# A change to a kernel

A Trainium2 kernel in raw Bass. Each change is traced through the code before it is run; then its result is given, and at the end why.

## The inputs

The reference program's inputs, by name, type and shape:

~~~text
x: float32 [6250, 128]
src: int32 [206250]
dst: int32 [206250]
edge_attr_48: float32 [206250, 48]
L0_gnn_w_self: float32 [128, 128]
L0_gnn_w_neigh: float32 [128, 128]
L0_gnn_b_neigh: float32 [128]
L1_gnn_Wl: float32 [128, 128]
L1_gnn_bl: float32 [128]
L1_gnn_Wr: float32 [128, 128]
L1_gnn_gn_weight: float32 [128]
L1_gnn_gn_bias: float32 [128]
L1_gnn_mean_scale: float32 [128]
L2_gnn_W: float32 [3, 128, 128]
L2_gnn_att_src: float32 [3, 4, 32]
L2_gnn_att_dst: float32 [3, 4, 32]
L2_gnn_bias: float32 [3, 128]
L3_gnn_u: float32 [64, 16]
L3_gnn_W1: float32 [288, 256]
L3_gnn_b1: float32 [256]
L3_gnn_W2: float32 [256, 128]
L3_gnn_b2: float32 [128]
~~~

## The kernel

This version passes the check below. Parts that the changes do not touch are left out, as marked.

~~~python
from collections import namedtuple
from contextlib import ExitStack
import concourse.bass as bass
from concourse import mybir
P = 128
D = 128
HEADS = 4
HC = D // HEADS
HW = HC + 1
AW = HEADS * HW
ROW = AW + HEADS
LAYERS = 3
EA = 48
# ... lines 14 to 16 left out
GROUP = 32
# ... lines 18 to 21 left out
PARTS = 3
LEAD = 8
BATCH = 4
SCAN_CHUNKS = 4
SCAN = SCAN_CHUNKS * P
STATS_LAYERS = 2
SUB = 2
SUB_SHIFT = 1
UNIT = 16 // SUB
RING = 4 * UNIT
CELL_GROUP = 128 // SUB
PAIR = 2
# ... lines 34 to 36 left out
FAR = -1.0e30
# ... lines 38 to 44 left out
DVE_E = mybir.EngineType.DVE
PE_E = mybir.EngineType.PE
BOUNDED = "tile indices are clamped to the last tile when the table is made"
# ... lines 48 to 56 left out
def build_graph_network(nc, g, a, out):
    NT, NS, NB, NR, NG = g.tiles, g.slots, g.blocks, g.rows, g.groups
    NTG = NT // TG
    KB = g.cell_blocks
    CG = KB * P // CELL_GROUP
    PER_BLOCK = P // CELL_GROUP
# ... lines 63 to 66 left out
    NBATCH = GROUP // BATCH
    FREE_REGIONS = 1 + FREE
    table = nc.dram_tensor("row_table", [NT * P, ROW], F32).ap()
# ... lines 70 to 77 left out
    with ExitStack() as ctx:
        def sb(name, shape, dt=F32):
            return ctx.enter_context(nc.sbuf_tensor(name, shape, dt))
        def sem(name):
            return ctx.enter_context(nc.semaphore(name))
        def sems(stage, names):
            return namedtuple(stage, names)(*[sem(f"{stage}_{n}") for n in names.split()])
        ctx.enter_context(nc.allow_non_contiguous_dma(reason="tables of indices, a few KB"))
        bank = ctx.enter_context(nc.psum_tensor("bank", [P, 8, 512], F32))
# ... lines 87 to 96 left out
        H = carve(NT * ROW).rearrange("p (t w) -> p t w", w=ROW)
        acc = sb("acc", [P, NT * ROW])
# ... lines 99 to 101 left out
        offsets = sb("offsets", [64, NR + 2 * GROUP], I32)
# ... lines 103 to 105 left out
        pick = carve(GROUP * P).rearrange("p (k e) -> p k e", e=P)
# ... lines 107 to 111 left out
        ident = sb("ident", [P, P])
# ... lines 113 to 139 left out
        def over(start, parts, *shape):
            size = 1
            for n in shape:
                size *= n
            v = scratch_mem[0:parts, start:start + size]
            return v.rearrange("p (a b) -> p a b", a=shape[0]) if len(shape) == 2 else v
# ... lines 146 to 162 left out
        bound_f = sb("bound_f", [P, 4])
        on_bound = sb("on_bound", [P, 2, NT])
        carry_diag = sb("carry_diag", [EA, 2 * EA])
        carry_row = sb("carry_row", [P, 2 * EA])
        start_flag = over(0, GROUP, 2, HEADS * P)
        end_flag = over(1024, GROUP, 2, HEADS * P)
# ... lines 169 to 175 stand in the diff
        cross = sb("cross", [HEADS, 2, GROUP])
        pick_t = scratch_mem[:, 3968:3968 + GROUP * P // 2].bitcast(BF16).rearrange("p (k e) -> p k e", k=GROUP)
        pick_dist = sb("pick_dist", [P, ROUND, P], BF16)
        log_scale = sb("log_scale", [1, HEADS])
        old_scale = sb("old_scale", [P, HEADS])
        acc_f = acc[:, :]
        big = gathered[:, :, :].rearrange("p a b -> p (a b)")
        at = 2 * NB * P
        sd_row = big[:, at:at + NB * SD_W].bitcast(I32).rearrange("p (k c) -> p k c", k=NB)
        dst_row = big[:, at + NB * SD_W:at + NB * (SD_W + P + 1)].rearrange("p (k c) -> p k c", k=NB)
# ... lines 186 to 205 left out
        CELL_HOMES, first = [], 0
# ... lines 207 to 239 left out
        cross_rows = sb("cross_rows", [GROUP, 2 * HEADS])
# ... lines 241 to 272 left out
        d0 = sems("d0", "begun made cells kept moved0 moved1 moved2 moved3 summed folded joined added keyed")
        d1 = sems("d1", "summed folded joined added")
        tick = sem("pool_tick")
        pe_tick = sem("tensor_tick")
        dve_tick = sem("vector_tick")
# ... lines 278 to 284 left out
        n3 = sems("n3", "scored weights weighed own_ready summed joined elu next turned copied hidden relu "
# ... lines 286 to 288 left out
        att = sems("att", "staged picked rows_loaded turned dst_scored summed added flags0 flags1 "
                          "scored score_rows firsts ends crossed cross_rows maxima max_back shifted prob "
                          "log_scale scale_rows scale weighted used apart")
        att_gathered = [[sem(f"att{n}_gathered{b}") for b in range(2)] for n in range(LAYERS)]
        cells_moved = [d0.moved0, d0.moved1, d0.moved2, d0.moved3]
        CB = CG // BUFS
        UNITS = CELL_GROUP // UNIT
        BLOCKS_AT_ONCE = BUFS // PER_BLOCK
        assert CB * BUFS == CG and NT % (UNITS - 1) == 0
        SECOND = NT // (UNITS - 1)
        st_loaded = [st.loaded0, st.loaded1]
# ... lines 300 to 306 stand in the diff
        SCANS_PER_GROUP = SCANS // (STATS_LAYERS * NG)
        assert SCANS_PER_GROUP * STATS_LAYERS * NG == SCANS and SCANS_PER_GROUP == 2
        EH = NR * P // 2
        PAIRS = NG // 2
        QG = GROUP // 4
        block = ctx.enter_context(nc.Block())
        def over_groups(eng, steps):
# ... lines 314 to 317 left out
            ahead = max(by for _, by in steps)
            for i in range(-ahead, 0):
# ... lines 320 to 326 left out
        def _(sp):
# ... lines 328 to 408 left out
            with sp.Fori(0, CB - 1) as it:
                for f in range(BUFS):
                    sp.wait_ge(d1.summed, it * BUFS + f + 1)
# ... lines 412 to 419 left out
            def load_dst(slot):
                sp.dma_start(pick_t, dst_rows[bass.ds(slot, GROUP), :].unsqueeze(0).to_broadcast([P, GROUP, P])
                             ).then_inc(att.rows_loaded, 16)
# ... lines 423 to 434 left out
            for n in range(LAYERS):
# ... lines 436 to 443 left out
                with sp.Fori(0, PAIRS - 1) as it:
                    for b in range(2):
                        slot = it * (2 * GROUP) + b * GROUP
                        sp.wait_ge(att.dst_scored, n * NG + it * 2 + b + 2)
                        load_dst(slot + 2 * GROUP)
                        sp.wait_ge(att.used, n * NG + it * 2 + b + 1)
# ... lines 450 to 462 left out
            sp.wait_ge(att.summed, (LAYERS * NG + 1) * NBATCH)
            sp.dma_start(X_LAST[:, 0:EARLY, :], x_kept[:, 0:EARLY, :]).then_inc(st.x_back, 16)
            sp.wait_ge(att.summed, (LAYERS * NG + 2) * NBATCH)
            sp.dma_start(X_LAST[:, EARLY:NT, :], x_kept[:, EARLY:NT, :]).then_inc(st.x_back, 16)
            with sp.Fori(0, NTG) as i:
                sp.wait_ge(n3.added, i + 1 + FREE)
# ... lines 469 to 472 left out
        def _(pool):
# ... lines 474 to 517 left out
            pool.wait_ge(d1.added, CG + 2)
# ... lines 519 to 535 left out
            def take_apart(G, q, slot):
                shape = [P, ROUND, P]
                if not (isinstance(G, int) and G + q == 0):
                    pool.wait_ge(att.picked, G * RNG + q)
                    pool.sem_inc(tick, 1)
                pool.tensor_tensor(pick_dist[:, :, :], col_index.unsqueeze(1).to_broadcast(shape),
                                   dst_local[:, bass.ds(slot + q * ROUND, ROUND)].unsqueeze(2).to_broadcast(shape),
                                   ALU.subtract).then_inc(att.apart, 1)
            def gather_group(n, it, b, with_picks):
                g = it * 2 + b
                slot = it * (2 * GROUP) + (b - 1) * GROUP
                pool.wait_ge(att.staged, n * (NG + 1) + g + 1)
                for q in range(RNG):
                    pool.wait_ge(att.summed, (n * NG + g) * NBATCH + (q + 1) * (ROUND // BATCH))
# ... lines 550 to 552 left out
                    for k in range(q * ROUND, (q + 1) * ROUND):
                        at = b * GROUP + k
# ... lines 555 to 557 left out
            for n in range(LAYERS):
                if n:
                    pool.wait_ge(att.summed, (n * NG + 2) * NBATCH)
# ... lines 561 to 566 left out
                if n == 0:
                    pool.sem_inc(att.summed, 2 * NBATCH)
# ... lines 569 to 573 left out
                for q in range(RNG):
                    pool.wait_ge(att.summed, (n * NG + NG) * NBATCH + (q + 1) * (ROUND // BATCH))
                    pool.sem_inc(tick, 1)
                    take_apart((n + 1) * NG - 1, q, (NG - 1) * GROUP)
                if n < LAYERS - 1:
                    if n == 0:
                        pool.sem_inc(n3.summed, FREE)
                    pool.wait_ge(n3.weighed, n + 1)
                    if n == STATS_LAYERS - 1:
                        for i in range(NTG):
                            pool.wait_ge(n3.summed, n * NTG + i + FREE)
# ... lines 585 to 591 left out
                    else:
                        with pool.Fori(0, NTG) as i:
                            pool.wait_ge(n3.summed, n * NTG + i + FREE)
# ... lines 595 to 597 left out
        def _(act):
# ... lines 599 to 601 left out
            def normalise(i, base, out, rows=x_flat):
                act.wait_ge(ln.coef, base + i + 1)
                act.sem_inc(act_tick, 1)
                for t in range(TG):
                    done = nc.scalar.activation(out(t), rows[:, bass.ds(i * (TG * D) + t * D, D)], ACT.Relu,
                                                scale=ln_coef[:, 0, t:t + 1], bias=ln_coef[:, 1, t:t + 1])
                done.then_inc(ln.normed, 1)
# ... lines 609 to 633 left out
            for batch in range(-(-2 * KB // 16)):
                first, last = 16 * batch, min(16 * (batch + 1), 2 * KB)
# ... lines 636 to 682 left out
            act.sem_inc(n2.summed, FREE)
            with act.Fori(0, NTG) as i:
                act.wait_ge(n2.centred, i + 1)
                act.wait_ge(n2.summed, i + FREE)
# ... lines 687 to 697 left out
            def act_picks(where, made):
# ... lines 699 to 701 left out
                nc.scalar.activation(pick[:, where:where + ROUND, :], pick_dist[:, :, :], ACT.Relu, scale=-1.0,
                                     bias=ones[:, 0:1]).then_inc(att.picked, 1)
                act.drain()
            for n in range(LAYERS):
# ... lines 706 to 708 left out
                if n == 0:
                    for stored in st_stored:
                        act.sem_inc(stored, 32 * FREE)
                for q in range(RNG):
                    act_picks(q * ROUND, n * NG * RNG + q + 1)
                def stage(b, use, slot):
# ... lines 715 to 725 stand in the diff
                    if ahead:
                        stage(1 - b, it + b, it * (2 * GROUP) + (b + 1) * GROUP)
                    for q in range(RNG):
                        if n < STATS_LAYERS and q == 2:
                            scan_out(n, g, 0)
# ... lines 731 to 741 stand in the diff
                act_group(PAIRS - 1, 0, True, False)
                act_group(PAIRS - 1, 1, False, False)
                act.wait_ge(n3.scored, n + 1)
                nc.scalar.activation(att_w[:, 2:4, :, :], att_w[:, 2:4, :, :], ACT.Exp).then_inc(n3.weights, 1)
                if n == 0:
                    act.sem_inc(n3.elu, FREE)
                def exp_min(i):
                    act.wait_ge(n3.summed, n * NTG + i + 1 + FREE)
# ... lines 750 to 753 left out
                    nc.scalar.activation(sq[:, :, :], sq[:, :, :], ACT.Exp, scale=-1.0).then_inc(n3.weights, 1)
# ... lines 755 to 778 left out
        def _(pe):
# ... lines 780 to 795 left out
            for n in range(LAYERS):
                pe.transpose(bank[:, n, 0:P], w_att[:, n, 0:D], ident[:, :]).then_inc(pre.w_made, 1)
# ... lines 798 to 807 left out
            for batch in range(batches):
                first, last = 16 * batch, min(16 * (batch + 1), 2 * KB)
# ... lines 810 to 817 left out
            for k in range(NB):
                pe.transpose(rows_a[:, k * P:(k + 1) * P], dst_row[:, k, 0:P], ident[:, :]).then_inc(pre.turned, 1)
                pe.transpose(rows_b[:, k * P:(k + 1) * P], src_row[:, k, :], ident[:, :]).then_inc(pre.turned, 1)
            pe.wait_ge(pre.copied_a, 2)
            for k in range(NB):
                pe.transpose(rows_a[:, k * P:(k + 1) * P], is_last[:, k, :], ident[:, :]).then_inc(pre.turned, 1)
# ... lines 824 to 839 left out
            second_stage(BUFS - 1, 0, range(NT), 3 * D + 1).then_inc(d0.summed, 1)
# ... lines 841 to 843 left out
            with pe.Fori(0, CB) as it:
                for f in range(BUFS):
                    for u in range(UNITS):
# ... lines 847 to 859 left out
                        if u == UNITS - 1:
                            mm.then_inc(d0.summed, 1)
                        if u == 5:
                            pe.wait_ge(d0.folded, it * BUFS + f + 2)
                            pe.wait_ge(d0.added, it * BUFS + f + 2)
# ... lines 865 to 867 left out
            second_stage(BUFS - 1, 1, range(NT), 3 * D + 1).then_inc(d0.summed, 1)
            for k in range(2):
                pe.wait_ge(d0.folded, CG + 2 + k)
                pe.wait_ge(d0.added, CG + 2 + k)
# ... lines 872 to 908 left out
            with pe.Fori(0, CB) as it:
                for f in range(BUFS):
# ... lines 911 to 914 left out
                    pe.wait_ge(d1.added, it * BUFS + f + 1)
                    combine(D).then_inc(d1.joined, 1)
                    second_stage(f, f % 2, range(NT // 2, NT), 3 * D).then_inc(d1.summed, 1)
            pe.wait_ge(d1.folded, CG + 2)
            pe.wait_ge(d1.added, CG + 1)
            combine(D).then_inc(d1.joined, 1)
            pe.wait_ge(d1.added, CG + 2)
# ... lines 922 to 957 left out
            for n in range(LAYERS):
                def score_quarter(j, slot):
                    _, at = nc.values_load_multi_w_load_instructions(
                        offsets[32:33, bass.ds(slot + 4 * j, 4)], engines=[PE_E], min_val=0,
                        max_val=(NT - 1) * PARTS * HEADS, skip_runtime_bounds_check_because=BOUNDED)
# ... lines 963 to 967 left out
                def scan_turn(n, group, q):
                    r = n * (NG * 2) + group * 2 + q
                    pe.wait_ge(st.scanned, r + 1 + FREE)
                    pe.wait_ge(st.copied, r * 2 + 2 * FREE)
                    pe.sem_inc(pe_tick, 1)
                    for m, scanned in enumerate((ea_max, ea_sum)):
                        for c in range(SCAN_CHUNKS):
                            mm = pe.transpose(bank[:, m, c * 2 * EA:(c + 1) * 2 * EA],
                                              scanned[:, c * P:(c + 1) * P], ident[0:2 * EA, 0:2 * EA])
                    mm.then_inc(st.turned, 1)
                if n == 0:
                    pe.sem_inc(att.added, FREE_REGIONS)
                    pe.sem_inc(st.turned, FREE)
                    pe.sem_inc(st.copied, 2 * FREE)
                if n == STATS_LAYERS:
# ... lines 983 to 986 left out
                def turn_scores(head):
                    pe.wait_ge(att.scored, head + 1)
                    for h in range(HEADS):
                        mm = pe.transpose(bank[0:GROUP, 3, h * P:(h + 1) * P], score[:, h, :], ident[:, :])
                    mm.then_inc(att.score_rows, 1)
# ... lines 992 to 1022 stand in the diff
                        pe.wait_ge(att.picked, G * RNG + m // (ROUND // BATCH) + 1)
                    pe.wait_ge(att.weighted, G * NBATCH + m + 1)
                    pe.wait_ge(att.added, G * STEPS + m + FREE + (1 if m >= 2 else 0))
                    for k in range(m * BATCH, (m + 1) * BATCH):
                        mm = pe.matmul(region(k)[:, 0:ROW], pick[:, k, :], gathered[:, b * GROUP + k, :],
                                       start=True, stop=True)
                    mm.then_inc(att.summed, 1)
                def pe_group(it, b, head, ahead):
# ... lines 1031 to 1063 stand in the diff
                        pe_group(it, b, True, True)
                pe_group(PAIRS - 1, 0, True, False)
                pe_group(PAIRS - 1, 1, False, False)
                if n < LAYERS - 1:
                    table_rows(n3.elu, n * NTG + FREE, n + 1, n + 1)
            pe.sem_inc(n3.added, FREE)
            with pe.Fori(0, NTG) as i:
                pe.wait_ge(n3.next, i + 1)
                pe.sem_inc(pe_tick, 1)
                for t in range(TG):
                    mm = pe.transpose(cols(4, t)[0:EA, :], cat[:, t, 2 * EA:3 * EA], ident[:, :])
                mm.then_inc(n3.turned, 1)
                pe.wait_ge(n3.added, i + FREE)
# ... lines 1077 to 1101 left out
        def _(dve):
            def then():
                dve.drain()
# ... lines 1105 to 1147 left out
            for t in range(2):
                done = dve.tensor_tensor(hot_lo[:, t * NB:(t + 1) * NB, :],
                                         col_index[:, :].unsqueeze(1).to_broadcast([P, NB, P]),
                                         merge_lo[:, t, :].unsqueeze(2).to_broadcast([P, NB, P]), ALU.is_equal)
            done.then_inc(pre.merged, 1)
# ... lines 1153 to 1181 left out
            for r in range(PER_BLOCK):
                done = dve.tensor_scalar(win[:, 0, r, :], step_of[:, 0:KB], sub_at[:, r:r + 1], None, ALU.mult)
            done.then_inc(pre.kept, 1)
# ... lines 1185 to 1196 left out
            dve.tensor_scalar(flag_a, flag_b, 1.0, -EDGE_FAR, ALU.subtract, ALU.mult).then_inc(pre.edge_flags, 1)
# ... lines 1198 to 1222 left out
            def part_rows(i, base):
                dve.wait_ge(ln.normed, base + i + 1 + FREE)
                dve.sem_inc(dve_tick, 1)
# ... lines 1226 to 1243 left out
            for first, n, rows in CELL_HOMES:
                done = dve.tensor_tensor(rows[:, :, 0:P], rows[:, :, 0:P],
                                         tmp[:, first:first + n].unsqueeze(2).to_broadcast([P, n, P]), ALU.subtract)
            done.then_inc(pre.keyed, 1)
# ... lines 1248 to 1265 left out
            dve.tensor_scalar(change[:, :, 1:P], is_last[:, :, 0:P - 1], FAR, None, ALU.mult).then_inc(pre.changes, 1)
# ... lines 1267 to 1295 left out
            def put_sum(group, joined, added, width):
                _, at = nc.values_load_multi_w_load_instructions(
                    acc_at[0:1, bass.ds(group, 1)], engines=[DVE_E], min_val=0, max_val=(NT - 2) * ROW,
                    skip_runtime_bounds_check_because=BOUNDED)
# ... lines 1300 to 1304 left out
            def fold(group, b, summed, width):
                dve.tensor_scalar(place[:, :], col256[:, :], rel_node[:, bass.ds(group, 1)], None, ALU.is_equal)
                dve.wait_ge(summed[0], summed[1])
                done = dve.tensor_reduce(folded[:, 0:D], bank[:, 4 + b, 0:3 * D].rearrange("p (m f) -> p f m", m=PARTS),
                                         AX.X, ALU.add)
                if width > D:
                    done = dve.tensor_copy(folded[:, D:width], bank[:, 4 + b, 3 * D:2 * D + width])
# ... lines 1312 to 1315 left out
            with dve.Fori(0, CB) as it:
                for f in range(BUFS):
                    group = it * BUFS + f
                    block, at = f // PER_BLOCK, f % PER_BLOCK * CELL_GROUP
# ... lines 1320 to 1323 left out
                    for u in range(UNITS):
                        dve.wait_ge(d0.cells, it * (BUFS * UNITS) + f * UNITS + u + 1)
                        for x, hot, width in ((1, hot_src, P), (0, hot_cell, CELLS)):
                            shape, first = [P, UNIT // PAIR, width, PAIR], u * UNIT % RING // PAIR
                            made = dve.tensor_tensor(
# ... lines 1329 to 1336 left out
                        if u == 4:
                            fold(group, f % 2, (d0.summed, group + 1), D + 1).then_inc(d0.folded, 1)
            then()
            dve.sem_inc(d0.keyed, 1)
            for k in range(3):
                put_sum(CG + k, (d0.joined, CG + 1 + k), (d0.added, CG + 1 + k), D + 1)
                if k < 2:
                    fold(CG + k, k, (d0.summed, CG + 1 + k), D + 1).then_inc(d0.folded, 1)
            dve.wait_ge(d0.added, CG + 4)
            for f in range(BUFS):
                dve.wait_ge(cells_moved[f], 16 * (CB + FREE))
            def scan_edges(n, group, q):
                r = n * (NG * 2) + group * 2 + q
                dve.wait_ge(st_loaded[q], 48 * (n * NG + 1) + group * 48)
                dve.wait_ge(st.turned, r + FREE)
                dve.wait_ge(st.scanned, r + FREE)
                dve.sem_inc(dve_tick, 1)
                dve.tensor_tensor_scan(ea_max, ea_flag[:, q, 0, :], ea_in[:, q, :], ea_max[:, SCAN - 1:SCAN],
                                       ALU.add, ALU.max)
                dve.tensor_tensor_scan(ea_sum, ea_flag[:, q, 1, :], ea_in[:, q, :], ea_sum[:, SCAN - 1:SCAN],
                                       ALU.mult, ALU.add).then_inc(st.scanned, 1)
            def keep_carry():
                dve.wait_ge(st.turned, SCANS + FREE)
                for m, scanned in enumerate((ea_sum, ea_max)):
                    done = dve.tensor_scalar(carry_diag[:, m * EA:(m + 1) * EA], ident[0:EA, 0:EA],
                                             scanned[0:EA, SCAN - 1:SCAN], None, ALU.mult)
                done.then_inc(st.carried, 1)
# ... lines 1364 to 1449 left out
            dve.sem_inc(d1.added, 1)
            then()
            with dve.Fori(0, CB) as it:
                for f in range(BUFS):
                    group = it * BUFS + f
                    put_sum(group + 2, (d1.joined, group + 1), (d1.added, group + 1), D)
                    fold(group + 2, f % 2, (d1.summed, group + 1), D).then_inc(d1.folded, 1)
            put_sum(CG + 2, (d1.joined, CG + 1), (d1.added, CG + 1), D)
            dve.wait_ge(d1.added, CG + 2)
            def mask_padding():
                for t in range(g.nodes // P, NT):
                    done = dve.tensor_scalar(acc_t[:, t, 0:D], acc_t[:, t, 0:D], real_node[:, t:t + 1], None, ALU.mult)
# ... lines 1462 to 1467 left out
            def sum_f(i):
                dve.wait_ge(n2.gelu, i + 1 + FREE)
                dve.sem_inc(dve_tick, 1)
# ... lines 1471 to 1496 left out
            if NTG > 2:
                with dve.Fori(0, NTG - 2) as i:
                    centre(i + 1).then_inc(n2.centred, 1)
                    sum_squares(i).then_inc(n2.summed, 1)
# ... lines 1501 to 1504 left out
            for i in range(max(NTG - 2, 0), NTG):
                then()
                sums = sum_squares(i)
                sums.then_inc(n2.summed if i < NTG - 1 else n2.gathered_sums, 1)
# ... lines 1509 to 1516 left out
            def table_parts(k, i):
# ... lines 1518 to 1520 left out
                dve.sem_inc(dve_tick, 1)
# ... lines 1522 to 1528 left out
                for part_no in range(1, PARTS):
# ... lines 1530 to 1533 left out
                    done = dve.tensor_copy(parts_t[:, bass.ds(i * TG, TG), part_no, :], rest[:, :, :])
                then()
            def normed(i):
                dve.wait_ge(n2.x_done, i + 1)
                dve.sem_inc(dve_tick, 1)
                norm_var(i)
            over_groups(dve, ((normed, 2), (lambda i: norm_coef(i, 2 * NTG), 2), (lambda i: table_parts(0, i), 0)))
            dve.wait_ge(tab.rows, NTG + FREE)
            dve.memset(acc[:, :], 0.0)
            dve.memset(cross[:, :, :], 0.0)
            dve.memset(log_scale[:, :], 0.0)
            dve.wait_ge(st.x_kept, 16)
            dve.memset(ea_max[:, SCAN - 1:SCAN], EDGE_START)
# ... lines 1547 to 1553 stand in the diff
                    dve.memset(acc[:, :], 0.0)
                dve.memset(carry_f[:, :], FAR)
                dve.memset(carry_b[:, :], FAR)
                def build_pick_t(part_no):
                    ks = slice(part_no * GROUP // 2, (part_no + 1) * GROUP // 2)
                    dve.tensor_scalar(pick_t[:, ks, :], pick_t[:, ks, :], part_index[:, 0:1], None,
                                      ALU.is_equal).then_inc(att.turned, 1)
                def group_rows(b):
                    return gathered[:, b * GROUP:(b + 1) * GROUP, :]
                def score_edges(head, b, use):
                    dve.wait_ge(att.dst_scored, head + 1)
                    dve.sem_inc(dve_tick, 1)
                    dve.tensor_reduce(raw[:, :, :], edp, AX.X, ALU.add)
                    then()
                    dve.wait_ge(att_gathered[n][b], 16 * GROUP + use * (16 * GROUP))
                    dve.sem_inc(dve_tick, 1)
                    dve.tensor_tensor(raw[:, :, :], raw[:, :, :],
                                      group_rows(b)[:, :, AW:ROW].rearrange("p s h -> p h s"), ALU.add)
                    then()
                    dve.scalar_tensor_tensor(out=score[:, :, :], in0=raw[:, :, :], scalar=SLOPE,
                                             in1=raw[:, :, :], op0=ALU.mult, op1=ALU.max
                                             ).then_inc(att.scored, 1)
                def first_scans(head, b, use):
                    dve.wait_ge(att_flags[b], 48 * (n * PAIRS + 1) + use * 48)
                    dve.wait_ge(att.score_rows, head + 1)
                    dve.tensor_tensor_scan(seg_f, start_flag[:, b, :], grp, FAR, ALU.add, ALU.max)
                    then()
                    dve.tensor_tensor_scan(seg_m[:, ::-1], end_flag[:, b, ::-1], seg_f[:, ::-1], FAR,
                                           ALU.add, ALU.max).then_inc(att.firsts, 1)
# ... lines 1583 to 1592 stand in the diff
                    dve.tensor_tensor(cross[:, 1, :], carry_b[:, 1:GROUP + 1], masks[:, b, 0, 1:GROUP + 1],
                                      ALU.add).then_inc(att.crossed, 1)
                def last_scans(head, b):
# ... lines 1596 to 1602 stand in the diff
                    then()
                    dve.tensor_tensor(grp_sb[:, P - 1::P], grp_sb[:, P - 1::P], cross_rows[:, HEADS:2 * HEADS],
                                      ALU.max)
                    then()
                    dve.tensor_tensor_scan(seg_f, start_flag[:, b, :], grp_sb, FAR, ALU.add, ALU.max)
                    then()
                    dve.tensor_tensor_scan(seg_m[:, ::-1], end_flag[:, b, ::-1], seg_f[:, ::-1], FAR,
                                           ALU.add, ALU.max).then_inc(att.maxima, 1)
                def shift_scores(head, b, slot):
                    dve.wait_ge(att.max_back, head + 1)
# ... lines 1613 to 1619 stand in the diff
                                      .to_broadcast([P, HEADS, GROUP]), ALU.mult).then_inc(att.used, 1)
                def rescale(G, slot):
                    _, at = nc.values_load_multi_w_load_instructions(
                        offsets[0:1, bass.ds(slot, 1)], engines=[DVE_E], min_val=0, max_val=(NT - 1) * ROW,
                        skip_runtime_bounds_check_because=BOUNDED)
                    then()
                    dve.wait_ge(att.scale, G + 1)
                    first = acc[:, bass.ds(at[0], AW)].rearrange("p (h c) -> p h c", h=HEADS)
                    dve.tensor_tensor(first, first, old_scale[:, :].unsqueeze(2).to_broadcast([P, HEADS, HW]),
# ... lines 1629 to 1681 stand in the diff
                if n == STATS_LAYERS:
                    join_streams()
                score_edges(n * NG, 0, 0)
                first_scans(n * NG, 0, 0)
                dve.wait_ge(att.rows_loaded, 16 * (n * NG + 2))
                for part_no in range(2):
                    build_pick_t(part_no)
                carries(n * NG, 0)
                last_scans(n * NG, 0)
                shift_scores(n * NG, 0, 0)
# ... lines 1692 to 1711 left out
                dve.tensor_tensor(att_w[:, 2:4, :, :], att_w[:, 2:4, :, :],
                                  att_w[:, 1, :, :].unsqueeze(1).to_broadcast([P, 2, NT, HEADS]),
                                  ALU.subtract).then_inc(n3.scored, 1)
# ... lines 1715 to 1725 left out
                def weigh_sums(i):
# ... lines 1727 to 1737 left out
                    else:
                        dve.wait_ge(n3.own_ready, n * NTG + i + 1)
                        dve.sem_inc(dve_tick, 1)
                    then()
                    done = dve.tensor_tensor(H[:, bass.ds(i * TG, TG), 0:D].rearrange("p t (h c) -> p t h c", h=HEADS),
                                             sums, xc[:, :, :].rearrange("p t (h c) -> p t h c", h=HEADS), ALU.add)
                    done.then_inc(n3.summed, 1)
                def elu(i, out):
                    dve.wait_ge(n3.weights, n * (NTG + 1) + i + 2)
                    dve.sem_inc(dve_tick, 1)
# ... lines 1748 to 1756 left out
            def mlp_rows(i):
# ... lines 1758 to 1766 left out
                else:
                    dve.wait_ge(n3.turned, 3 * i)
                    dve.sem_inc(dve_tick, 1)
# ... lines 1770 to 1777 left out
            def join_rows(i):
                x_group = X_LAST[:, bass.ds(i * TG, TG), :]
                dve.wait_ge(ln.normed, 3 * NTG + i + 1 + FREE)
                dve.sem_inc(dve_tick, 1)
# ... lines 1782 to 1785 left out
            def mlp_out(i):
                x_group = X_LAST[:, bass.ds(i * TG, TG), :]
                dve.wait_ge(n3.product, i + 1)
                dve.tensor_tensor(x_group, x_group, by_tile(flat(2)), ALU.add).then_inc(n3.added, 1)
# ... lines 1790 to 1831 left out
~~~

## The check

Each version is built for the chip and then run in the instruction-level simulator with its race detector on. The run must end, and the outputs must be finite and agree with the reference within bounds. A version can fail by a data race, a semaphore race, a deadlock, NaN or inf, wrong values, a read of memory that it has not written, or a refusal by the build. The simulator fills memory that was never written with NaN and refuses most reads of bytes that still belong to an earlier tile.

## Change 1, to the kernel above

~~~diff
--- before.py
+++ after.py
@@ -169,7 +169,8 @@
         seg_f = over(2048, GROUP, 512)
         seg_m = over(2560, GROUP, 512)
         grp_sb = over(3072, GROUP, 512)
-        raw, score, prob = (over(3584 + n * P, P, HEADS, GROUP) for n in range(3))
+        raw, score = (over(3584 + n * P, P, HEADS, GROUP) for n in range(2))
+        prob = sb("prob", [P, 2, HEADS, GROUP])
         masks = sb("masks", [HEADS, 2, 3, GROUP + 1])
         carry_f = sb("carry_f", [HEADS, GROUP + 1])
         carry_b = sb("carry_b", [HEADS, GROUP + 1])
@@ -300,7 +301,7 @@
         st_stored = [st.stored0, st.stored1]
         att_flags = [att.flags0, att.flags1]
         RNG = GROUP // ROUND
-        BACK_AT, ENDS_AT, CROSS_AT, SCALE_AT = 288, 288, 352, 384
+        BACK_AT, SCALE_AT, ENDS_AT, CROSS_AT = 0, P, GROUP * PARTS * HEADS, GROUP * PARTS * HEADS + 2 * GROUP
         def region(k):
             return bank[:, 4 + k % (2 * BATCH) // 2, k % 2 * ROW:(k % 2 + 1) * ROW]
         SCANS = NR // (2 * SCAN_CHUNKS)
@@ -715,11 +716,11 @@
                     act.wait_ge(att_gathered[n][b], 16 * GROUP + use * (16 * GROUP))
                     nc.scalar.copy(staged_idx[:, b * GROUP:(b + 1) * GROUP],
                                    src_of[:, bass.ds(slot + 2 * GROUP, GROUP)]).then_inc(att.staged, 1)
-                def act_exps(head):
+                def act_exps(head, b):
                     act.wait_ge(att.shifted, head + 1)
-                    nc.scalar.activation(prob[:, :, :], score[:, :, :], ACT.Exp).then_inc(att.prob, 1)
+                    nc.scalar.activation(prob[:, b, :, :], score[:, :, :], ACT.Exp).then_inc(att.prob, 1)
                     act.wait_ge(att.scale_rows, head + 1)
-                    nc.scalar.activation(old_scale[:, :], bank[:, 5, SCALE_AT:SCALE_AT + HEADS], ACT.Exp
+                    nc.scalar.activation(old_scale[:, :], bank[:, 3, SCALE_AT:SCALE_AT + HEADS], ACT.Exp
                                          ).then_inc(att.scale, 1)
                 def act_group(it, b, head, ahead):
                     g = it * 2 + b
@@ -731,11 +732,11 @@
                         if n < STATS_LAYERS and q == RNG - 1:
                             scan_out(n, g, 1)
                         if head:
-                            if q == RNG - 1:
-                                act_exps(n * NG + g + 1)
+                            if q == RNG // 2:
+                                act_exps(n * NG + g + 1, 1 - b)
                             act_picks(q * ROUND, (n * NG + g + 1) * RNG + q + 1)
                 stage(0, 0, 0)
-                act_exps(n * NG)
+                act_exps(n * NG, 0)
                 with act.Fori(0, PAIRS - 1) as it:
                     for b in range(2):
                         act_group(it, b, True, True)
@@ -992,31 +993,32 @@
                 def turn_ends(head):
                     pe.wait_ge(att.firsts, head + 1)
                     pe.sem_inc(pe_tick, 1)
-                    pe.transpose(bank[0:HEADS, 5, ENDS_AT:ENDS_AT + GROUP], seg_f[:, P - 1::P],
+                    pe.transpose(bank[0:HEADS, 2, ENDS_AT:ENDS_AT + GROUP], seg_f[:, P - 1::P],
                                  ident[0:GROUP, 0:GROUP])
-                    pe.transpose(bank[0:HEADS, 5, ENDS_AT + GROUP:ENDS_AT + 2 * GROUP], seg_m[:, 0::P],
+                    pe.transpose(bank[0:HEADS, 2, ENDS_AT + GROUP:ENDS_AT + 2 * GROUP], seg_m[:, 0::P],
                                  ident[0:GROUP, 0:GROUP]).then_inc(att.ends, 1)
                 def turn_crossings(head):
                     pe.wait_ge(att.crossed, head + 1)
                     pe.sem_inc(pe_tick, 1)
-                    pe.transpose(bank[0:GROUP, 5, CROSS_AT:CROSS_AT + HEADS], cross[:, 0, :], ident[0:HEADS, 0:HEADS])
-                    pe.transpose(bank[0:GROUP, 5, CROSS_AT + HEADS:CROSS_AT + 2 * HEADS], cross[:, 1, :],
+                    pe.transpose(bank[0:GROUP, 2, CROSS_AT:CROSS_AT + HEADS], cross[:, 0, :], ident[0:HEADS, 0:HEADS])
+                    pe.transpose(bank[0:GROUP, 2, CROSS_AT + HEADS:CROSS_AT + 2 * HEADS], cross[:, 1, :],
                                  ident[0:HEADS, 0:HEADS]).then_inc(att.cross_rows, 1)
                 def turn_maxima(head):
                     pe.wait_ge(att.maxima, head + 1)
                     pe.sem_inc(pe_tick, 1)
                     for h in range(HEADS):
-                        mm = pe.transpose(bank[:, 4, BACK_AT + h * GROUP:BACK_AT + (h + 1) * GROUP],
+                        mm = pe.transpose(bank[:, 3, BACK_AT + h * GROUP:BACK_AT + (h + 1) * GROUP],
                                           seg_m[:, h * P:(h + 1) * P], ident[0:GROUP, 0:GROUP])
                     mm.then_inc(att.max_back, 1)
                 def spread_scale(head):
                     pe.wait_ge(att.picked, head * RNG + 1)
-                    pe.wait_ge(att.log_scale, head + 1)
-                    pe.matmul(bank[:, 5, SCALE_AT:SCALE_AT + HEADS], pick[0:1, 0, :], log_scale[:, :],
+                    pe.wait_ge(att.used, head + 1)
+                    pe.matmul(bank[:, 3, SCALE_AT:SCALE_AT + HEADS], pick[0:1, 0, :], log_scale[:, :],
                               start=True, stop=True).then_inc(att.scale_rows, 1)
-                def score_half(part_no, slot, turned):
-                    pe.wait_ge(att.turned, turned + part_no + 1)
-                    for j in range(part_no * QG // 2, (part_no + 1) * QG // 2):
+                def score_some(first, last, slot, turned):
+                    for j in range(first, last):
+                        if j % (QG // 2) == 0:
+                            pe.wait_ge(att.turned, turned + j // (QG // 2) + 1)
                         score_quarter(j, slot)
                 def sum_batch(G, b, m):
                     if m % (ROUND // BATCH) == 0:
@@ -1031,33 +1033,32 @@
                     g = it * 2 + b
                     G = n * NG + g
                     slot = it * (2 * GROUP) + (b + 2) * GROUP
-                    for m in range(4):
+                    for m in range(NBATCH):
                         sum_batch(G, b, m)
-                    if n < STATS_LAYERS:
-                        scan_turn(n, g, 0)
-                    for m in range(4, NBATCH):
-                        sum_batch(G, b, m)
-                    if n < STATS_LAYERS:
-                        scan_turn(n, g, 1)
+                        if head and m == 2:
+                            turn_scores(G + 1)
+                        if head and m == 3:
+                            turn_ends(G + 1)
+                        if head and m == 4:
+                            turn_crossings(G + 1)
+                        if head and m == 5:
+                            turn_maxima(G + 1)
+                        if n < STATS_LAYERS and m >= 6:
+                            scan_turn(n, g, m - 6)
+                        if ahead and m == 5:
+                            score_some(0, 2, slot, (G + 2) * 2)
+                        if ahead and m == 6:
+                            score_some(2, 5, slot, (G + 2) * 2)
                     if head:
-                        turn_scores(G + 1)
-                        turn_ends(G + 1)
-                        turn_crossings(G + 1)
-                    if ahead:
-                        score_half(0, slot, (G + 2) * 2)
-                    if head:
-                        turn_maxima(G + 1)
                         spread_scale(G + 1)
                     if ahead:
-                        score_half(1, slot, (G + 2) * 2)
-                for part_no in range(2):
-                    score_half(part_no, 0, n * NG * 2)
+                        score_some(5, QG, slot, (G + 2) * 2)
+                score_some(0, QG, 0, n * NG * 2)
                 turn_scores(n * NG)
                 turn_ends(n * NG)
-                for part_no in range(2):
-                    score_half(part_no, GROUP, (n * NG + 1) * 2)
                 turn_crossings(n * NG)
                 turn_maxima(n * NG)
+                score_some(0, QG, GROUP, (n * NG + 1) * 2)
                 spread_scale(n * NG)
                 with pe.Fori(0, PAIRS - 1) as it:
                     for b in range(2):
@@ -1547,7 +1548,7 @@
             dve.memset(ea_sum[:, SCAN - 1:SCAN], 0.0).then_inc(st.scanned, FREE)
             then()
             edp = bank[:, 2, 0:GROUP * PARTS * HEADS].rearrange("p (s m h) -> p h s m", m=PARTS, h=HEADS)
-            back = bank[:, 4, BACK_AT:BACK_AT + P].rearrange("p (h s) -> p h s", h=HEADS)
+            back = bank[:, 3, BACK_AT:BACK_AT + P].rearrange("p (h s) -> p h s", h=HEADS)
             grp = bank[0:GROUP, 3, :]
             for n in range(LAYERS):
                 if n:
@@ -1583,10 +1584,10 @@
                 def carries(head, b):
                     dve.wait_ge(att.ends, head + 1)
                     dve.tensor_tensor_scan(carry_f[:, 1:GROUP + 1], masks[:, b, 1, 0:GROUP],
-                                           bank[0:HEADS, 5, ENDS_AT:ENDS_AT + GROUP], carry_f[:, 0:1],
+                                           bank[0:HEADS, 2, ENDS_AT:ENDS_AT + GROUP], carry_f[:, 0:1],
                                            ALU.add, ALU.max)
                     dve.tensor_tensor_scan(carry_b[:, 0:GROUP][:, ::-1], masks[:, b, 2, 0:GROUP][:, ::-1],
-                                           bank[0:HEADS, 5, ENDS_AT + GROUP:ENDS_AT + 2 * GROUP][:, ::-1], FAR,
+                                           bank[0:HEADS, 2, ENDS_AT + GROUP:ENDS_AT + 2 * GROUP][:, ::-1], FAR,
                                            ALU.add, ALU.max)
                     then()
                     dve.tensor_tensor(cross[:, 0, :], carry_f[:, 0:GROUP], masks[:, b, 0, 0:GROUP], ALU.add)
@@ -1596,7 +1597,7 @@
                     dve.wait_ge(att.cross_rows, head + 1)
                     dve.sem_inc(dve_tick, 1)
                     dve.tensor_copy(carry_f[:, 0:1], carry_f[:, GROUP:GROUP + 1])
-                    dve.tensor_copy(cross_rows[:, :], bank[0:GROUP, 5, CROSS_AT:CROSS_AT + 2 * HEADS])
+                    dve.tensor_copy(cross_rows[:, :], bank[0:GROUP, 2, CROSS_AT:CROSS_AT + 2 * HEADS])
                     dve.tensor_copy(grp_sb, grp)
                     then()
                     dve.tensor_tensor(grp_sb[:, 0::P], grp_sb[:, 0::P], cross_rows[:, 0:HEADS], ALU.max)
@@ -1613,7 +1614,7 @@
                     dve.tensor_tensor(score[:, :, :], score[:, :, :], back, ALU.subtract
                                       ).then_inc(att.shifted, 1)
                     dve.tensor_tensor(log_scale[:, :], cross_rows[0:1, 0:HEADS],
-                                      bank[0:1, 4, BACK_AT:BACK_AT + P:GROUP], ALU.subtract
+                                      bank[0:1, 3, BACK_AT:BACK_AT + P:GROUP], ALU.subtract
                                       ).then_inc(att.log_scale, 1)
                     dve.tensor_tensor(group_rows(b)[:, :, AW:ROW].rearrange("p s h -> p h s"), back,
                                       last_edge[:, bass.ds(slot, GROUP)].unsqueeze(1)
@@ -1629,53 +1630,51 @@
                                       ALU.mult).then_inc(att.added, 1)
                     dve.wait_ge(att.prob, G + 1)
                 tile_at = [None] * BATCH
-                def weigh_and_add(G, b, slot, first, last):
-                    for k in range(first, last):
-                        if k < GROUP and k % BATCH == 0:
-                            batch_rows = group_rows(b)[:, k:k + BATCH, 0:AW].rearrange("p s (h c) -> p s h c", h=HEADS)
-                            dve.tensor_tensor(batch_rows, batch_rows,
-                                              prob[:, :, k:k + BATCH].rearrange("p h s -> p s h").unsqueeze(3)
-                                              .to_broadcast([P, BATCH, HEADS, HW]), ALU.mult).then_inc(att.weighted, 1)
-                        if k >= LEAD:
-                            x = k - LEAD
-                            if x % BATCH == 0:
-                                _, at = nc.values_load_multi_w_load_instructions(
-                                    offsets[0:1, bass.ds(slot + x, BATCH)], engines=[DVE_E], min_val=0,
-                                    max_val=(NT - 1) * ROW, skip_runtime_bounds_check_because=BOUNDED)
-                                tile_at[:] = at
-                                dve.wait_ge(att.summed, (G + 2) * NBATCH + x // BATCH + 1)
-                                dve.sem_inc(dve_tick, 1)
-                            row = acc[:, bass.ds(tile_at[x % BATCH], ROW)]
-                            then()
-                            done = dve.tensor_tensor(row, row, region(x), ALU.add)
-                            if x % BATCH == BATCH - 1:
-                                done.then_inc(att.added, 1)
+                def weigh(G, b, m):
+                    batch_rows = group_rows(b)[:, m * BATCH:(m + 1) * BATCH, 0:AW].rearrange("p s (h c) -> p s h c", h=HEADS)
+                    dve.tensor_tensor(batch_rows, batch_rows,
+                                      prob[:, b, :, m * BATCH:(m + 1) * BATCH].rearrange("p h s -> p s h").unsqueeze(3)
+                                      .to_broadcast([P, BATCH, HEADS, HW]), ALU.mult).then_inc(att.weighted, 1)
+                def add_batch(G, slot, m):
+                    _, at = nc.values_load_multi_w_load_instructions(
+                        offsets[0:1, bass.ds(slot + m * BATCH, BATCH)], engines=[DVE_E], min_val=0,
+                        max_val=(NT - 1) * ROW, skip_runtime_bounds_check_because=BOUNDED)
+                    dve.wait_ge(att.summed, (G + 2) * NBATCH + m + 1)
+                    dve.sem_inc(dve_tick, 1)
+                    for k in range(BATCH):
+                        row = acc[:, bass.ds(at[k], ROW)]
+                        then()
+                        done = dve.tensor_tensor(row, row, region(m * BATCH + k), ALU.add)
+                    done.then_inc(att.added, 1)
                 def dve_group(it, b, head, ahead):
                     g = it * 2 + b
                     G = n * NG + g
                     slot = it * (2 * GROUP) + b * GROUP
                     use = it + b
                     rescale(G, slot)
-                    weigh_and_add(G, b, slot, 0, 20)
-                    if n < STATS_LAYERS:
-                        scan_edges(n, g, 0)
-                    weigh_and_add(G, b, slot, 20, 32)
-                    if n < STATS_LAYERS:
-                        scan_edges(n, g, 1)
-                    weigh_and_add(G, b, slot, 32, 40)
-                    if head:
-                        score_edges(G + 1, 1 - b, use)
-                        first_scans(G + 1, 1 - b, use)
-                        carries(G + 1, 1 - b)
-                    if ahead:
-                        dve.wait_ge(att.rows_loaded, 16 * (n * NG + 3 + b) + it * 32)
-                        build_pick_t(0)
-                    if head:
-                        last_scans(G + 1, 1 - b)
-                    if ahead:
-                        build_pick_t(1)
-                    if head:
-                        shift_scores(G + 1, 1 - b, slot + GROUP)
+                    weigh(G, b, 0)
+                    weigh(G, b, 1)
+                    for m in range(NBATCH):
+                        if m + 2 < NBATCH:
+                            weigh(G, b, m + 2)
+                        add_batch(G, slot, m)
+                        if head and m == 0:
+                            score_edges(G + 1, 1 - b, use)
+                        if head and m == 1:
+                            first_scans(G + 1, 1 - b, use)
+                        if head and m == 2:
+                            carries(G + 1, 1 - b)
+                        if ahead and m == 2:
+                            dve.wait_ge(att.rows_loaded, 16 * (n * NG + 3 + b) + it * 32)
+                            build_pick_t(0)
+                        if head and m == 3:
+                            last_scans(G + 1, 1 - b)
+                        if ahead and m == 3:
+                            build_pick_t(1)
+                        if head and m == 5:
+                            shift_scores(G + 1, 1 - b, slot + GROUP)
+                        if n < STATS_LAYERS and m in (4, 6):
+                            scan_edges(n, g, m // 2 - 2)
                 dve.wait_ge(att.rows_loaded, 16 * (n * NG + 1))
                 for part_no in range(2):
                     build_pick_t(part_no)
~~~

### Trace

1. The hunks, in order.
 - `prob` leaves scratch and becomes `sb("prob", [P, 2, HEADS, GROUP])`.
 - Constants: `BACK_AT` 0, `SCALE_AT` 128, `ENDS_AT` 384, `CROSS_AT` 448.
 - `act_exps` takes `b`, reads scale from bank 3, and runs at `q == RNG // 2`.
 - PE: ends and crossings go to bank 2, maxima and scale to bank 3. `spread_scale` waits `att.used` instead of `att.log_scale`. `score_half` becomes `score_some`.
 - `pe_group` interleaves head work, scan turns and scores with the eight batches. The prologue is reordered.
 - DVE: `back`, ends, crossings and log scale read the new banks. `weigh_and_add` becomes `weigh` and `add_batch`, with head steps at m = 0, 1, 2, 3 and 5 and scans at m = 4 and 6.

2. Bank layout. `edp` fills bank 2 columns 0..383 (32·3·4). Ends are 384..447 and crossings 448..455, so nothing overlaps and all stay under 512. In bank 3, `grp` is partitions 0..31 by 512 columns; `back` is 0..127 and scale 128..131, both over `grp`'s columns. That overlay needs ordering, tested in step 4.

3. Bank 2 in time, for group G. Can PE write while DVE reads? `turn_ends(G+1)` waits `att.firsts`, which DVE raises after `score_edges(G+1)` has read `edp`. `turn_crossings` waits `att.crossed`, after both `carries` scans read the ends. The next PE writer is `score_some(0, 2, ...)` at m = 5, placed after `turn_maxima`, which waits `att.maxima`; that follows the `cross_rows` copy. The next DVE read of bank 2 is `score_edges(G+2)`, behind `att.dst_scored`. The line raising that is left out, inside `score_quarter`, whose j order is still 0..7. No other bank 2 write falls between one head's quarters.

4. Bank 3 in time. `turn_maxima` overwrites `grp`, but only after `att.maxima`, and `dve.tensor_copy(grp_sb, grp)` precedes that. `shift_scores` has three reads of `back`; the third raises `att.used`. Would `spread_scale` collide with that third read under a `log_scale` wait? It now has `pe.wait_ge(att.used, head + 1)`, so all three are finished, and `log_scale` was written by the instruction before on DVE's FIFO queue. ACT reads scale after `att.scale_rows`. The next bank 3 writer, `turn_scores(G+2)`, waits `att.scored` G+3; DVE raises it after `rescale(G+1)`, which waits `att.scale` G+2, ACT's read. Closed, and needed: the PSUM page makes any two engines on one bank and quadrant an error.

5. `prob` halves. `act_exps(G+1, 1-b)` writes half 1-b while `weigh(G, b, m)` reads half b. Half 1-b was last read by `weigh` of G-1, earlier on DVE than the `att.shifted` increment that ACT awaits. The reader of G+1 passes `dve.wait_ge(att.prob, G + 1)` in its own `rescale`. The prologue fills half 0 for group 0; NG is even, so layers line up. Growth is 1 KiB per partition.

6. `score`, `old_scale`, `log_scale`. `score_edges(G+1)` now rewrites `score` early in group G; ACT's exp of G's scores is finished because `rescale(G)` waits `att.prob` G+1. `old_scale` is rewritten after `scale_rows` of G+1, behind `att.used`, which follows `rescale(G)`'s reads on DVE. `log_scale` for G+2 comes after `rescale(G+1)`, hence after PE's use.

7. `att.added` counts. Per group, `rescale` gives 1 and the batches 8; the initial increment is 1 + FREE. Before `sum_batch(G, b, m)` reuses the regions of m-2, the count is 1+FREE+9G+1+(m-1) = 9G+m+1+FREE, the written wait for m ≥ 2 if STEPS is 9. For m = 0, 1 it is 9G+m+FREE, also matching. STEPS' definition is left out, but increment counts per group are unchanged. The order weigh m+2 before add m reproduces `LEAD = 8`.

8. Deadlock between PE and DVE, middle group.
 - DVE: rescale, w0, w1, w2, a0, score_edges, w3, a1, first_scans, w4, a2, carries, build 0, w5, a3, last_scans, build 1, w6, a4, scan 0, w7, a5, shift, a6, scan 1, a7.
 - PE: s0, s1, s2, turn_scores, s3, turn_ends, s4, crossings, s5, maxima, scores 0-1, s6, scan_turn 0, scores 2-4, s7, scan_turn 1, scale, scores 5-7.

 s2 needs w2, a0. `first_scans` needs turn_scores: after s2. s3 needs w3, a1, both before `first_scans`. `carries` needs turn_ends after s3. s4 needs w4, a2, before `carries`. `last_scans` needs crossings after s4. s5 needs w5, a3, before it. `shift` needs maxima after s5; s6 needs w6, a4 and s7 needs w7, a5. `scan 1` needs scan_turn 0, after s6, and scan_turn 0 needs scan 0 at m = 4. No cycle. `score_some` waits turned at j = 0 and j = 4, built at DVE m = 2 and 3.

9. ACT in the ring. `act_exps(G+1)` waits `scale_rows`, raised after scan_turn 1, which waits `st.copied` 2r+2·FREE, that is `scan_out(g, 0)`. The test `q == 2` for `scan_out(g, 0)` precedes `act_exps` in the body even if RNG // 2 is 2, so it has been issued. Could `scan_out(g, 1)`, now after the exps, be needed by scan_turn 1? No; only by group g+1's scan_turn 0. `spread_scale` needs picked (G+1)·RNG+1, made at q = 0. The increments of `scan_out` are left out; two per turn is implied by `r * 2`.

10. Pool and SP. The gather of G+1 waits sums of G-1, so the earlier `score_edges(G+1)` merely stalls. Pool's take-apart of G+1 at q waits picks of q-1; PE's s0..s7 of G use picks of G, already requested. The wait `16 * (n * NG + 3 + b) + it * 32` at m = 2 now precedes `scan_edges(g)`. The load comes from SP iteration g, gated on dst_scored G+2, from PE group G-1, and it is ahead of that iteration's later waits. Lines 450 to 462 are left out, so any cross-group wait there cannot be traced.

11. Prologue. PE: eight scores, turn_scores, turn_ends, crossings, maxima, eight scores of the next group, scale. DVE builds the second `pick_t` before `carries`; its rows depend on SP after the first scores. Second scores need no DVE bank 2 read to be pending: maxima was awaited. `spread_scale` needs `att.used`, which `shift_scores` gives without awaiting PE beyond `max_back`. It closes.

12. Same-engine hazards on DVE. The Trainium skill's Vector page says that program order does not make a read-after-write safe. `carries` writes `carry_f`, and `last_scans` reads it after a3's `then()` calls. `cross_rows` and `score` are read in `shift_scores` after the drains of a4 and a5. `scan 0` and `scan 1` are split by a5 and a6. Each `acc` add keeps its own `then()`. `shift_scores` writes columns AW:ROW of half 1-b, while PE reads half b.

13. Operands: each DVE operation has one PSUM tensor input, transposes keep their shapes, and `m // 2 - 2` gives 0 and 1. `att.log_scale` is still incremented without a waiter; no wait can be met wrongly by it.

14. Weighing: the riskiest new access is PE writing scale into bank 3 while DVE still reads `back`, closed by `pe.wait_ge(att.used, head + 1)`; second is `score_some(0, 2, ...)` in bank 2, closed by `att.maxima`. No fault follows from the printed lines; the residual doubt is in the unseen SP waits. The forecast is a pass.

Verdict before the run: it passes the check (chance of passing: 83 in 100).

### Result

The version passed the check. It also gave the right result on a Trainium2 chip.

## Why change 1 passed

A near version failed with a data race:

~~~text
PsumBankConflict: PSUM bank conflict (core 0): DVE READ(bank) and the earlier PE WRITE(bank) both use PSUM bank 5, partitions 0-31, and nothing orders them: the earlier instruction is PE instruction #13832 and engine DVE is only synchronized with PE instructions through #13826.
Prior Instruction I-6799 :  PE Matmult out=[dt.float32@bank_set+2916:[[4096, 32], [1, 4]]] in=[dt.float32@ident_set:[[128, 4], [1, 4]], dt.float32@cross_set+32:[[64, 4], [1, 32]]] start_tensor_calc=True stop_tensor_calc=True is_transpose=True tile_size=(32, 32) tile_position=(0, 0)  update:S[att_cross_rows]++1
[cut]
~~~

From that version to this one (the hunks that bear on the fault; 5 others are left out):

~~~diff
--- before.py
+++ after.py
@@ -302,5 +302,5 @@
         att_flags = [att.flags0, att.flags1]
         RNG = GROUP // ROUND
-        BACK_AT, ENDS_AT, CROSS_AT, SCALE_AT = 288, 288, 352, 384
+        BACK_AT, SCALE_AT, ENDS_AT, CROSS_AT = 0, P, GROUP * PARTS * HEADS, GROUP * PARTS * HEADS + 2 * GROUP
         def region(k):
             return bank[:, 4 + k % (2 * BATCH) // 2, k % 2 * ROW:(k % 2 + 1) * ROW]
@@ -994,13 +994,13 @@
                     pe.wait_ge(att.firsts, head + 1)
                     pe.sem_inc(pe_tick, 1)
-                    pe.transpose(bank[0:HEADS, 5, ENDS_AT:ENDS_AT + GROUP], seg_f[:, P - 1::P],
+                    pe.transpose(bank[0:HEADS, 2, ENDS_AT:ENDS_AT + GROUP], seg_f[:, P - 1::P],
                                  ident[0:GROUP, 0:GROUP])
-                    pe.transpose(bank[0:HEADS, 5, ENDS_AT + GROUP:ENDS_AT + 2 * GROUP], seg_m[:, 0::P],
+                    pe.transpose(bank[0:HEADS, 2, ENDS_AT + GROUP:ENDS_AT + 2 * GROUP], seg_m[:, 0::P],
                                  ident[0:GROUP, 0:GROUP]).then_inc(att.ends, 1)
                 def turn_crossings(head):
                     pe.wait_ge(att.crossed, head + 1)
                     pe.sem_inc(pe_tick, 1)
-                    pe.transpose(bank[0:GROUP, 5, CROSS_AT:CROSS_AT + HEADS], cross[:, 0, :], ident[0:HEADS, 0:HEADS])
-                    pe.transpose(bank[0:GROUP, 5, CROSS_AT + HEADS:CROSS_AT + 2 * HEADS], cross[:, 1, :],
+                    pe.transpose(bank[0:GROUP, 2, CROSS_AT:CROSS_AT + HEADS], cross[:, 0, :], ident[0:HEADS, 0:HEADS])
+                    pe.transpose(bank[0:GROUP, 2, CROSS_AT + HEADS:CROSS_AT + 2 * HEADS], cross[:, 1, :],
                                  ident[0:HEADS, 0:HEADS]).then_inc(att.cross_rows, 1)
                 def turn_maxima(head):
@@ -1035,29 +1036,28 @@
                     for m in range(NBATCH):
                         sum_batch(G, b, m)
-                        if n < STATS_LAYERS and m in (2, NBATCH - 1):
-                            scan_turn(n, g, 0 if m == 2 else 1)
+                        if head and m == 2:
+                            turn_scores(G + 1)
                         if head and m == 3:
-                            turn_scores(G + 1)
+                            turn_ends(G + 1)
                         if head and m == 4:
-                            turn_ends(G + 1)
+                            turn_crossings(G + 1)
                         if head and m == 5:
-                            turn_crossings(G + 1)
-                        if m == 6:
-                            if ahead:
-                                score_half(0, slot, (G + 2) * 2)
-                            if head:
-                                turn_maxima(G + 1)
-                    if ahead:
-                        score_half(1, slot, (G + 2) * 2)
+                            turn_maxima(G + 1)
+                        if n < STATS_LAYERS and m >= 6:
+                            scan_turn(n, g, m - 6)
+                        if ahead and m == 5:
+                            score_some(0, 2, slot, (G + 2) * 2)
+                        if ahead and m == 6:
+                            score_some(2, 5, slot, (G + 2) * 2)
                     if head:
                         spread_scale(G + 1)
-                for part_no in range(2):
-                    score_half(part_no, 0, n * NG * 2)
+                    if ahead:
+                        score_some(5, QG, slot, (G + 2) * 2)
+                score_some(0, QG, 0, n * NG * 2)
                 turn_scores(n * NG)
                 turn_ends(n * NG)
-                for part_no in range(2):
-                    score_half(part_no, GROUP, (n * NG + 1) * 2)
                 turn_crossings(n * NG)
                 turn_maxima(n * NG)
+                score_some(0, QG, GROUP, (n * NG + 1) * 2)
                 spread_scale(n * NG)
                 with pe.Fori(0, PAIRS - 1) as it:
@@ -1598,5 +1598,5 @@
                     dve.sem_inc(dve_tick, 1)
                     dve.tensor_copy(carry_f[:, 0:1], carry_f[:, GROUP:GROUP + 1])
-                    dve.tensor_copy(cross_rows[:, :], bank[0:GROUP, 5, CROSS_AT:CROSS_AT + 2 * HEADS])
+                    dve.tensor_copy(cross_rows[:, :], bank[0:GROUP, 2, CROSS_AT:CROSS_AT + 2 * HEADS])
                     dve.tensor_copy(grp_sb, grp)
                     then()
@@ -1659,21 +1659,21 @@
                             weigh(G, b, m + 2)
                         add_batch(G, slot, m)
-                        if n < STATS_LAYERS and m in (0, 5):
-                            scan_edges(n, g, m % 2)
+                        if head and m == 0:
+                            score_edges(G + 1, 1 - b, use)
                         if head and m == 1:
-                            score_edges(G + 1, 1 - b, use)
+                            first_scans(G + 1, 1 - b, use)
                         if head and m == 2:
-                            first_scans(G + 1, 1 - b, use)
-                        if head and m == 3:
                             carries(G + 1, 1 - b)
-                        if ahead and m == 3:
+                        if ahead and m == 2:
                             dve.wait_ge(att.rows_loaded, 16 * (n * NG + 3 + b) + it * 32)
                             build_pick_t(0)
-                        if head and m == 4:
+                        if head and m == 3:
                             last_scans(G + 1, 1 - b)
-                        if ahead and m == 4:
+                        if ahead and m == 3:
                             build_pick_t(1)
-                        if head and m == 6:
+                        if head and m == 5:
                             shift_scores(G + 1, 1 - b, slot + GROUP)
+                        if n < STATS_LAYERS and m in (4, 6):
+                            scan_edges(n, g, m // 2 - 2)
                 dve.wait_ge(att.rows_loaded, 16 * (n * NG + 1))
                 for part_no in range(2):
~~~

The riskiest spot is a head transpose that PE issues between batches while DVE is still adding batches. `region(k)` covers banks 4 to 7: even batches lie in banks 4 and 5, odd ones in 6 and 7. The new version puts ends and crossings in bank 2, for example `pe.transpose(bank[0:GROUP, 2, CROSS_AT:CROSS_AT + HEADS]`, and maxima and scale in bank 3, so no `add_batch` read shares their bank.

In the near version crossings stayed in bank 5. The element offset 2916 is 5·512 + 352 + 4, the second crossing transpose. PE issued it at `m == 5`, where its own wait is `att.crossed`, which DVE raised in `carries` at `m == 3`; the `sum_batch` for m = 5 before it waits for adds only through batch 3. DVE then ran `add_batch` for m = 4, rows 16 to 19, of which two lie in bank 5, before `last_scans` waited `att.cross_rows`. In the printed lines that is the only DVE read of bank 5 between the `att.crossed` increment and the `att.cross_rows` wait. PE #13826 fits the second ends transpose: four matmuls and two transposes make #13832.

The rule that two engines on one bank and quadrant need ordering comes from the message, and the PSUM page agrees. Within banks 2 and 3 the handshakes close the rest: `att.firsts`, `att.crossed`, `att.maxima`, `att.used`, and `att.scale` ahead of the next `att.scored`. The starting kernel kept bank 5 safe by finishing `weigh_and_add(G, b, slot, 32, 40)` before `score_edges`.

The trace in hindsight. The forecast was right. Steps 3 and 4 decided it, walking banks 2 and 3 through each writer and reader. The gap is that no step asks why the head work may now run between `add_batch` calls: the regions in banks 4 to 7 are never set against the old homes in banks 4 and 5, which is what the near run shows. Step 7's counts hold on recount, 9 per group if STEPS is 9. Steps 3 (the `att.dst_scored` increment), 7 (STEPS), 9 (`scan_out`) and 10 (SP waits) rest on left-out lines; the simulator pass settles those doubts for the check, and the correct chip result is a separate observation.

To carry over. When PE and DVE work that used to follow an accumulation loop is interleaved with it, list the PSUM bank of each moved write and compare it with the banks the loop's reads touch at every trip that no wait orders against that write; here a write at PE's m = 5 met a read at DVE's m = 4. Different columns of one bank do not separate two engines.
